# A change to a kernel

A Trainium2 kernel in Tile for eight cores. Each change is traced through the code before it is run; then its result is given, and at the end why.

## The reference

~~~python
import numpy as np
import jax
import jax.numpy as jnp
def _softmax(x, axis=-1):
    return jax.nn.softmax(x, axis=axis)
def _gelu(x):
    return jax.nn.gelu(x, approximate=True)
def _silu(x):
    return jax.nn.silu(x)
def _sigmoid(x):
    return jax.nn.sigmoid(x)
def _layernorm(x, axis=-1, eps=1e-05):
    m = jnp.mean(x, axis=axis, keepdims=True)
    v = jnp.var(x, axis=axis, keepdims=True)
    return (x - m) / jnp.sqrt(v + eps)
def _scatter_add(tgt, idx, src, axis=0):
    return tgt.at[idx].add(src)
def _segment_sum(src, seg, n):
    return jax.ops.segment_sum(src, seg, n)
kernel_name = 'mk_conv_seq_d2_conv_nchw256_r2_9fb0ec'
def setup_float32(seed: int=0):
    np.random.seed(seed)
    _w = jnp.asarray
    def _rec_inputs():
        import jax
        import jax.numpy as jnp
        _gk = jax.random.key(0)
        x = 7.22e-05 + 1 * jax.random.normal(jax.random.fold_in(_gk, 1), (8, 128, 32, 32), jnp.float32)
        return x
    x = _rec_inputs()
    def _L0_conv_setup():
        import jax, jax.numpy as jnp
        import numpy as np
        C = 128
        C_BAR = C // 8
        key = jax.random.key(0)
        ks = jax.random.split(key, 8)
        B, H, W = (8, 32, 32)
        s = lambda fan_in: 1.0 / np.sqrt(fan_in)
        x = jax.random.normal(ks[0], (B, C, H, W), dtype=jnp.float32)
        Wf = jax.random.normal(ks[1], (C_BAR, C), dtype=jnp.float32) * s(C)
        bf = jax.random.normal(ks[2], (C_BAR,), dtype=jnp.float32) * 0.01
        Wg = jax.random.normal(ks[3], (C_BAR, C), dtype=jnp.float32) * s(C)
        bg = jax.random.normal(ks[4], (C_BAR,), dtype=jnp.float32) * 0.01
        Wh = jax.random.normal(ks[5], (C, C), dtype=jnp.float32) * s(C)
        bh = jax.random.normal(ks[6], (C,), dtype=jnp.float32) * 0.01
        gamma = jnp.full((1,), 0.5, dtype=jnp.float32)
        return {'x': x, 'Wf': Wf, 'bf': bf, 'Wg': Wg, 'bg': bg, 'Wh': Wh, 'bh': bh, 'gamma': gamma}
    _L0_conv_all = _L0_conv_setup()
    _L0_conv_in = {k: v for k, v in _L0_conv_all.items() if k in ('Wf', 'bf', 'Wg', 'bg', 'Wh', 'bh', 'gamma')}
    del _L0_conv_all
    def _L1_conv_setup():
        import jax, jax.numpy as jnp
        import numpy as np
        NUM_GROUPS = 32
        NUM_FEATURES = 128
        EPS = 1e-05
        key = jax.random.key(0)
        x = jax.random.normal(key, (32, NUM_FEATURES, 32, 32), dtype=jnp.float32)
        gamma = jnp.ones((NUM_FEATURES,), jnp.float32)
        beta = jnp.zeros((NUM_FEATURES,), jnp.float32)
        return {'x': x, 'gamma': gamma, 'beta': beta}
    _L1_conv_all = _L1_conv_setup()
    _L1_conv_in = {k: v for k, v in _L1_conv_all.items() if k in ('gamma', 'beta')}
    del _L1_conv_all
    return {'x': x, 'L0_conv_Wf': _L0_conv_in['Wf'], 'L0_conv_bf': _L0_conv_in['bf'], 'L0_conv_Wg': _L0_conv_in['Wg'], 'L0_conv_bg': _L0_conv_in['bg'], 'L0_conv_Wh': _L0_conv_in['Wh'], 'L0_conv_bh': _L0_conv_in['bh'], 'L0_conv_gamma': _L0_conv_in['gamma'], 'L1_conv_gamma': _L1_conv_in['gamma'], 'L1_conv_beta': _L1_conv_in['beta']}
def reference_float32(x, L0_conv_Wf, L0_conv_bf, L0_conv_Wg, L0_conv_bg, L0_conv_Wh, L0_conv_bh, L0_conv_gamma, L1_conv_gamma, L1_conv_beta):
    import jax
    import jax.numpy as jnp
    def _L0_conv_ref(x, Wf, bf, Wg, bg, Wh, bh, gamma):
        import jax, jax.numpy as jnp
        import numpy as np
        C = 128
        C_BAR = C // 8
        B, Cc, H, W = x.shape
        N = H * W
        xf = x.reshape(B, Cc, N)
        x_f = jnp.einsum('oc,bcn->bon', Wf, xf) + bf[None, :, None]
        x_g = jnp.einsum('oc,bcn->bon', Wg, xf) + bg[None, :, None]
        x_h = jnp.einsum('oc,bcn->bon', Wh, xf) + bh[None, :, None]
        s = jnp.einsum('bci,bcj->bij', x_f, x_g)
        beta = jax.nn.softmax(s, axis=-1)
        o = jnp.einsum('bci,bij->bcj', x_h, beta).reshape(B, Cc, H, W)
        return x + gamma[0] * o
    def _L1_conv_ref(x, gamma, beta):
        import jax, jax.numpy as jnp
        import numpy as np
        NUM_GROUPS = 32
        NUM_FEATURES = 128
        EPS = 1e-05
        B, C, H, W = x.shape
        k = NUM_FEATURES // NUM_GROUPS
        x_flat = x.reshape(B, C, H * W)
        nrm = jnp.linalg.norm(x_flat, axis=2, keepdims=True)
        x_n = x_flat / jnp.maximum(nrm, 1e-12)
        cos = jnp.einsum('bcn,bdn->cd', x_n, x_n) / B
        _, idx = jax.lax.top_k(-jnp.abs(cos).T, k)
        s = x.sum(axis=(2, 3))
        sq = (x * x).sum(axis=(2, 3))
        gs = s + s[:, idx[:, 1:]].sum(axis=-1)
        gsq = sq + sq[:, idx[:, 1:]].sum(axis=-1)
        N = k * H * W
        mean = gs / N
        var = gsq / N - mean * mean
        inv = jax.lax.rsqrt(var + EPS)
        x_hat = (x - mean[:, :, None, None]) * inv[:, :, None, None]
        return gamma[None, :, None, None] * x_hat + beta[None, :, None, None]
    def _gn(v, G=32, eps=1e-05):
        B_, C_, H_, W_ = v.shape
        g = v.reshape(B_, G, C_ // G, H_, W_)
        m = jnp.mean(g, axis=(2, 3, 4), keepdims=True)
        s = jnp.var(g, axis=(2, 3, 4), keepdims=True)
        return ((g - m) / jnp.sqrt(s + eps)).reshape(v.shape)
    def _ln_c(v, eps=1e-06):
        m = jnp.mean(v, axis=1, keepdims=True)
        s = jnp.var(v, axis=1, keepdims=True)
        return (v - m) / jnp.sqrt(s + eps)
    def _ln_t(v, eps=1e-05):
        m = jnp.mean(v, axis=-1, keepdims=True)
        s = jnp.var(v, axis=-1, keepdims=True)
        return (v - m) / jnp.sqrt(s + eps)
    def _to_tokens(v):
        B_, C_, H_, W_ = v.shape
        return v.reshape(B_, C_, H_ * W_).transpose(0, 2, 1)
    def _from_tokens(t, like):
        B_, C_, H_, W_ = like.shape
        return t.transpose(0, 2, 1).reshape(B_, C_, H_, W_)
    x = _L0_conv_ref(x, L0_conv_Wf, L0_conv_bf, L0_conv_Wg, L0_conv_bg, L0_conv_Wh, L0_conv_bh, L0_conv_gamma)
    x = _L1_conv_ref(x, L1_conv_gamma, L1_conv_beta)
    return x
_drawn_inputs = setup_float32
def setup_float32(seed=0):
    import zlib
    import numpy as np
    out = dict(_drawn_inputs(seed))
    spreads = {'L1_conv_gamma': (1.0, 0.2), 'L1_conv_beta': (0.0, 0.1)}
    factors = {'L0_conv_bf': 5.102, 'L0_conv_bg': 8.0, 'L0_conv_bh': 3.777}
    for name, (base, spread) in spreads.items():
        noise = np.random.default_rng([zlib.crc32(name.encode()), seed]).standard_normal(out[name].shape)
        drawn = base * np.exp(spread * noise) if base else spread * noise
        out[name] = jnp.asarray(drawn.astype(out[name].dtype))
    for name, factor in factors.items():
        out[name] = (out[name] * factor).astype(out[name].dtype)
    return out
def setup_inputs():
    return {k: jnp.asarray(v).astype(jnp.bfloat16) for k, v in setup_float32(0).items()}
def reference(**inputs):
    out = reference_float32(**{k: v.astype(jnp.float32) for k, v in inputs.items()})
    return jax.tree.map(lambda v: v.astype(jnp.bfloat16), out)
~~~

## The kernel

This version passes the check below.

~~~python
from concourse import mybir
from concourse.masks import make_identity
F32 = mybir.dt.float32
BF16 = mybir.dt.bfloat16
F16 = mybir.dt.float16
ALU = mybir.AluOpType
AF = mybir.ActivationFunctionType
AX = mybir.AxisListType
NB, C, N = 8, 128, 1024
CB = 16
NCH = 8
GROUPS = [list(range(8))]
def input_shard_spec():
    return {"x": (("core_a", "core_b", "hbm"), None, None, None)}
def kernel(tc, ins, outs):
    nc = tc.nc
    out = outs[0]
    x = ins["x"][0].rearrange("c h w -> c (h w)")
    outv = out.rearrange("b c h w -> c b (h w)")
    with (
        tc.sbuf_pool(name="const", bufs=1) as cp,
        tc.sbuf_pool(name="work", bufs=1) as wp,
        tc.sbuf_pool(name="p", bufs=3) as pp,
        tc.sbuf_pool(name="small", bufs=3) as sp,
    ):
        x_sb = wp.tile([C, N], BF16, name="x_sb")
        wf = cp.tile([CB, C], BF16, name="wf")
        wg = cp.tile([CB, C], BF16, name="wg")
        wh = cp.tile([C, C], BF16, name="wh")
        bf = cp.tile([CB, 1], BF16, name="bf")
        bh = cp.tile([1, C], BF16, name="bh")
        gam = cp.tile([C, 1], BF16, name="gam")
        g1 = cp.tile([C, 1], BF16, name="g1")
        b1 = cp.tile([C, 1], BF16, name="b1")
        nc.sync.dma_start(out=x_sb[:, 0:512], in_=x[:, 0:512])
        nc.scalar.dma_start(out=wf[:], in_=ins["L0_conv_Wf"][:, :])
        nc.scalar.dma_start(out=wg[:], in_=ins["L0_conv_Wg"][:, :])
        nc.sync.dma_start(out=x_sb[:, 512:1024], in_=x[:, 512:1024])
        nc.scalar.dma_start(out=wh[:], in_=ins["L0_conv_Wh"][:, :])
        nc.gpsimd.dma_start(out=bf[:], in_=ins["L0_conv_bf"][:].unsqueeze(1))
        nc.gpsimd.dma_start(out=bh[:], in_=ins["L0_conv_bh"][:].unsqueeze(0))
        nc.gpsimd.dma_start(out=gam[:], in_=ins["L0_conv_gamma"][:].unsqueeze(0).to_broadcast([C, 1]))
        nc.gpsimd.dma_start(out=g1[:], in_=ins["L1_conv_gamma"][:].unsqueeze(1))
        nc.gpsimd.dma_start(out=b1[:], in_=ins["L1_conv_beta"][:].unsqueeze(1))
        gamf = cp.tile([C, 1], F32, name="gamf")
        nc.vector.tensor_copy(out=gamf[:], in_=gam[:])
        ident = cp.tile([C, C], BF16, name="ident")
        make_identity(nc, ident[:])
        ident16 = cp.tile([C, C], F16, name="ident16")
        nc.vector.tensor_copy(out=ident16[:], in_=ident[:])
        identf = cp.tile([C, C], F32, name="identf")
        nc.vector.tensor_copy(out=identf[:], in_=ident[:])
        iota3 = cp.tile([C, 3, C], F32, name="iota3")
        nc.gpsimd.iota(iota3[:], pattern=[[0, 3], [1, C]], base=0, channel_multiplier=0, allow_small_or_imprecise_dtypes=True)
        ones = cp.tile([1, C], BF16, name="ones")
        nc.vector.memset(ones[:], 1.0)
        half = cp.tile([C, 1], F32, name="half")
        nc.gpsimd.memset(half[:], -0.5)
        eps = cp.tile([C, 1], F32, name="eps")
        nc.gpsimd.memset(eps[:], 1e-5)
        yT = wp.tile([C, NCH, C + 1], BF16, name="yT")
        nc.gpsimd.memset(yT[:, :, C : C + 1], 1.0)
        y_all = wp.tile([C, NB, N], BF16, name="y_all")
        cs_all = wp.tile([C, NB, 66], F32, name="cs_all")
        A = cp.tile([C, C], BF16, name="A")
        bv = cp.tile([C, 1], F32, name="bv")
        whT = cp.tile([C, C], BF16, name="whT")
        v = wp.tile([C, N], BF16, name="v")
        hT = wp.tile([C, NCH, C], F32, name="hT")
        y_bf = wp.tile([C, N], BF16, name="y_bf")
        with (
            tc.psum_pool(name="ps_y", bufs=1) as psy,
            tc.psum_pool(name="ps_s", bufs=3) as pss,
        ):
            pre = pss.tile([C, 1024], F32, name="s")
            nc.tensor.matmul(pre[:, 0:C], lhsT=wf[:], rhs=wg[:], start=True, stop=True)
            nc.tensor.matmul(pre[:, 512 : 512 + 1], lhsT=wg[:], rhs=bf[:], start=True, stop=True)
            nc.vector.tensor_copy(out=A[:], in_=pre[:, 0:C])
            nc.vector.tensor_copy(out=bv[:], in_=pre[:, 512:513])
            pre2 = pss.tile([C, 2048], BF16, name="s")
            nc.tensor.transpose(pre2[:, 0:C], wh[:], ident[:])
            nc.vector.tensor_copy(out=whT[:], in_=pre2[:, 0:C])
            vp = pss.tile([C, 1024], F32, name="s")
            for h in range(2):
                sl = slice(h * 512, h * 512 + 512)
                nc.tensor.matmul(vp[:, sl], lhsT=A[:], rhs=x_sb[:, sl], start=True, stop=True)
            nc.vector.tensor_scalar(out=v[:, 0:512], in0=vp[:, 0:512], scalar1=bv[:, 0:1], scalar2=None, op0=ALU.add)
            nc.scalar.activation(v[:, 512:1024], vp[:, 512:1024], AF.Identity, bias=bv[:, 0:1])
            y_ps = psy.tile([C, N], F32, name="y_ps")
            for h in range(2):
                sl = slice(h * 512, h * 512 + 512)
                nc.tensor.matmul(y_ps[:, sl], lhsT=ident[:], rhs=x_sb[:, sl], start=True, stop=False)
            def scores(i):
                s = pss.tile([C, 1024], F32, name="s")
                for h in range(2):
                    sl = slice(h * 512, h * 512 + 512)
                    nc.tensor.matmul(s[:, sl], lhsT=v[:, i * 128 : i * 128 + 128], rhs=x_sb[:, sl], start=True, stop=True)
                return s
            s_cur = scores(0)
            hp = pss.tile([C, 1024], F32, name="s")
            for i in range(NCH):
                o = hp[:, i * 128 : i * 128 + 128]
                nc.tensor.matmul(o, lhsT=ones[:], rhs=bh[:], start=True, stop=False, skip_group_check=True)
                nc.tensor.matmul(o, lhsT=x_sb[:, i * 128 : i * 128 + 128], rhs=whT[:], start=False, stop=True, skip_group_check=True)
            nc.scalar.activation(hT[:].rearrange("p a b -> p (a b)"), hp[:], AF.Copy, scale=gamf[:, 0:1])
            for i in range(NCH):
                s_next = scores(i + 1) if i + 1 < NCH else None
                nm = sp.tile([C, 1], F32, name="nm")
                nc.vector.tensor_reduce(out=nm[:], in_=s_cur[:], axis=AX.X, op=ALU.max, negate=True)
                P = pp.tile([C, N], BF16, name="P")
                rs = sp.tile([C, 1], F32, name="rs")
                nc.scalar.activation(P[:], s_cur[:], AF.Exp, bias=nm[:, 0:1], accum_out=rs[:])
                rr = sp.tile([C, 1], F32, name="rr")
                nc.vector.reciprocal(rr[:], rs[:])
                hn = sp.tile([C, C], BF16, name="hn")
                nc.vector.tensor_scalar(out=hn[:], in0=hT[:, i, :], scalar1=rr[:, 0:1], scalar2=None, op0=ALU.mult)
                for h in range(2):
                    sl = slice(h * 512, h * 512 + 512)
                    nc.tensor.matmul(y_ps[:, sl], lhsT=hn[:], rhs=P[:, sl], start=False, stop=(i == NCH - 1))
                s_cur = s_next
            nc.vector.tensor_copy(out=y_bf[:, 0:512], in_=y_ps[:, 0:512])
            nc.scalar.copy(y_bf[:, 512:1024], y_ps[:, 512:1024])
        with (
            tc.psum_pool(name="ps_t", bufs=2) as pst,
            tc.psum_pool(name="ps_g", bufs=1) as psg,
        ):
            for q in range(2):
                tp = pst.tile([C, 4, C], BF16, name="tp")
                for k in range(4):
                    j = q * 4 + k
                    nc.tensor.transpose(tp[:, k, :], y_bf[:, j * 128 : j * 128 + 128], ident[:])
                if q == 0:
                    nc.vector.tensor_copy(out=yT[:, 0:4, 0:C], in_=tp[:])
                else:
                    nc.scalar.copy(yT[:, 4:8, 0:C], tp[:])
            G = psg.tile([C, C + 1], F32, name="G")
            for j in range(NCH):
                nc.tensor.matmul(G[:], lhsT=yT[:, j, 0:C], rhs=yT[:, j, :], start=(j == 0), stop=(j == NCH - 1))
            cs = wp.tile([C, 66], F32, name="cs")
            Gs = wp.tile([C, C], F32, name="Gs")
            junk = wp.tile([C, C], F32, name="junk")
            sq = wp.tile([C, 1], F32, name="sq")
            nc.scalar.copy(cs[:, 64:65], G[:, C : C + 1])
            nc.vector.scalar_tensor_tensor(out=junk[:], in0=G[:, 0:C], scalar=1.0, in1=identf[:], op0=ALU.mult, op1=ALU.mult, accum_out=cs[:, 65:66])
            nc.scalar.copy(Gs[:], G[:, 0:C])
            nc.gpsimd.tensor_scalar(out=sq[:], in0=cs[:, 65:66], scalar1=1e-24, scalar2=None, op0=ALU.max)
            r = wp.tile([C, 1], F32, name="r")
            nc.gpsimd.tensor_tensor(out=r[:], in0=sq[:], in1=half[:], op=ALU.pow)
            D = wp.tile([C, C], F32, name="D")
            nc.vector.tensor_scalar(out=D[:], in0=identf[:], scalar1=r[:, 0:1], scalar2=None, op0=ALU.mult)
            GD = psg.tile([C, C], F32, name="GD")
            nc.tensor.matmul(GD[:], lhsT=Gs[:], rhs=D[:], start=True, stop=True)
            nc.vector.tensor_scalar(out=cs[:, 0:64].bitcast(F16), in0=GD[:], scalar1=r[:, 0:1], scalar2=None, op0=ALU.mult)
            with tc.collective(replica_groups=GROUPS, shared_outs=[cs_all[:], y_all[:]], sems=2) as cc:
                i1 = cc.remote_dma_broadcast_einops(cs_all[:], cs[:], remote_sem=cc.sems[0], repeat="R p f -> S p R f")
                i2 = cc.remote_dma_broadcast_einops(y_all[:], y_bf[:], remote_sem=cc.sems[1], repeat="R p f -> S p R f")
                cc.wait_inc(cc.sems[0], i1, acquire=[cs_all[:]])
                cc.wait_inc(cc.sems[1], i2, acquire=[y_all[:]])
            CC = psg.tile([C, C], F32, name="CC")
            for b in range(NB):
                nc.tensor.matmul(CC[:], lhsT=ident16[:], rhs=cs_all[:, b, 0:64].bitcast(F16), start=(b == 0), stop=(b == NB - 1))
            na = wp.tile([C, C], F32, name="na")
            nc.vector.tensor_scalar(out=na[:].bitcast(mybir.dt.int32), in0=CC[:].bitcast(mybir.dt.int32), scalar1=-2147483648, scalar2=None, op0=ALU.bitwise_or)
            m8 = wp.tile([C, 8], F32, name="m8")
            nc.vector.max(out=m8[:], in_=na[:])
            ix = wp.tile([C, 8], mybir.dt.uint32, name="ix")
            nc.vector.max_index(out=ix[:], in_max=m8[:], in_values=na[:])
            ixf = wp.tile([C, 8], F32, name="ixf")
            nc.vector.tensor_copy(out=ixf[:], in_=ix[:])
            oh = wp.tile([C, 3, C], BF16, name="oh")
            nc.vector.tensor_tensor(out=oh[:], in0=iota3[:], in1=ixf[:, 1:4].unsqueeze(2).to_broadcast([C, 3, C]), op=ALU.is_equal)
            MT = psg.tile([C, C], F32, name="MT")
            nc.tensor.matmul(MT[:], lhsT=ident[:], rhs=ident[:], start=True, stop=False)
            for k in range(3):
                nc.tensor.matmul(MT[:], lhsT=oh[:, k, :], rhs=ident[:], start=False, stop=(k == 2))
            MTs = wp.tile([C, C], F32, name="MTs")
            nc.vector.tensor_scalar(out=MTs[:], in0=MT[:], scalar1=1.0 / 4096.0, scalar2=None, op0=ALU.mult)
            gs = psg.tile([C, 2, NB], F32, name="gs")
            nc.tensor.matmul(gs[:], lhsT=MTs[:], rhs=cs_all[:, :, 64:66].rearrange("p b t -> p t b"), start=True, stop=True)
            mean = wp.tile([C, NB], F32, name="mean")
            msq = wp.tile([C, NB], F32, name="msq")
            var = wp.tile([C, NB], F32, name="var")
            a = wp.tile([C, NB], F32, name="a")
            d = wp.tile([C, NB], F32, name="d")
            nc.scalar.activation(msq[:], gs[:, 0, :], AF.Square)
            nc.vector.tensor_copy(out=mean[:], in_=gs[:, 0, :])
            nc.vector.tensor_tensor(out=var[:], in0=gs[:, 1, :], in1=msq[:], op=ALU.subtract)
            nc.scalar.activation(var[:], var[:], AF.Sqrt, bias=eps[:, 0:1])
            nc.vector.reciprocal(a[:], var[:])
            nc.vector.tensor_scalar(out=a[:], in0=a[:], scalar1=g1[:, 0:1], scalar2=None, op0=ALU.mult)
            nc.vector.scalar_tensor_tensor(out=d[:], in0=mean[:], scalar=-1.0, in1=a[:], op0=ALU.mult, op1=ALU.mult)
            nc.vector.tensor_scalar(out=d[:], in0=d[:], scalar1=b1[:, 0:1], scalar2=None, op0=ALU.add)
            o_sb = wp.tile([C, NB, N], BF16, name="o_sb")
            for b in range(NB):
                nc.vector.tensor_scalar(out=o_sb[:, b, :], in0=y_all[:, b, :], scalar1=a[:, b : b + 1], scalar2=d[:, b : b + 1], op0=ALU.mult, op1=ALU.add)
                eng = nc.sync if b % 2 == 0 else nc.scalar
                eng.dma_start(out=outv[:, b, :], in_=o_sb[:, b, :])
~~~

## The check

Each version is built for the chip and then run in the instruction-level simulator with its race detector on. The run must end, and the outputs must be finite and agree with the reference within bounds. A version can fail by a data race, a semaphore race, a deadlock, NaN or inf, wrong values, a read of memory that it has not written, or a refusal by the build. The simulator fills memory that was never written with NaN and refuses most reads of bytes that still belong to an earlier tile. Tile gives a tile its slot at its first write; tiles of one tag take their slots in the order in which the code first writes them, while other ready work may be reordered; a deadlock over slots is found when the kernel is built.

## Change 1, to the kernel above

~~~diff
--- before.py
+++ after.py
@@ -1,8 +1,12 @@
 from concourse import mybir
 from concourse.masks import make_identity
+from concourse.libnrt import ArmIdentity
+from concourse.kernels.custom_comms.operand import get_peer_info
 F32 = mybir.dt.float32
 BF16 = mybir.dt.bfloat16
 F16 = mybir.dt.float16
+I32 = mybir.dt.int32
+U32 = mybir.dt.uint32
 ALU = mybir.AluOpType
 AF = mybir.ActivationFunctionType
 AX = mybir.AxisListType
@@ -10,18 +14,37 @@
 CB = 16
 NCH = 8
 GROUPS = [list(range(8))]
+CHIP_NODE = 128
+Z_LO, Z_HI = 1e-25, 1e25
 def input_shard_spec():
     return {"x": (("core_a", "core_b", "hbm"), None, None, None)}
+def _routes():
+    pa = {}
+    for k in range(CHIP_NODE):
+        arm = ArmIdentity(k, n=CHIP_NODE)
+        pa[arm.logical] = arm.pa
+    routes = {}
+    for src, p in pa.items():
+        routes[src] = get_peer_info(p, pa[src - src % 8])
+    counts = {
+        sum(bin(routes[base + r].peer_dma_mask).count("1") for r in range(1, 8))
+        for base in range(0, CHIP_NODE, 8)
+    }
+    assert len(counts) == 1
+    return routes, counts.pop()
 def kernel(tc, ins, outs):
     nc = tc.nc
     out = outs[0]
     x = ins["x"][0].rearrange("c h w -> c (h w)")
     outv = out.rearrange("b c h w -> c b (h w)")
+    routes, arrivals = _routes()
     with (
         tc.sbuf_pool(name="const", bufs=1) as cp,
         tc.sbuf_pool(name="work", bufs=1) as wp,
         tc.sbuf_pool(name="p", bufs=3) as pp,
         tc.sbuf_pool(name="small", bufs=3) as sp,
+        tc.psum_pool(name="ps_s", bufs=2) as pss,
+        tc.psum_pool(name="ps_1", bufs=1) as ps1,
     ):
         x_sb = wp.tile([C, N], BF16, name="x_sb")
         wf = cp.tile([CB, C], BF16, name="wf")
@@ -32,166 +55,194 @@
         gam = cp.tile([C, 1], BF16, name="gam")
         g1 = cp.tile([C, 1], BF16, name="g1")
         b1 = cp.tile([C, 1], BF16, name="b1")
+        nc.sync.dma_start(out=wf[:], in_=ins["L0_conv_Wf"][:, :])
+        nc.scalar.dma_start(out=wg[:], in_=ins["L0_conv_Wg"][:, :])
+        nc.gpsimd.dma_start(out=bf[:], in_=ins["L0_conv_bf"][:].unsqueeze(1))
         nc.sync.dma_start(out=x_sb[:, 0:512], in_=x[:, 0:512])
-        nc.scalar.dma_start(out=wf[:], in_=ins["L0_conv_Wf"][:, :])
-        nc.scalar.dma_start(out=wg[:], in_=ins["L0_conv_Wg"][:, :])
-        nc.sync.dma_start(out=x_sb[:, 512:1024], in_=x[:, 512:1024])
-        nc.scalar.dma_start(out=wh[:], in_=ins["L0_conv_Wh"][:, :])
-        nc.gpsimd.dma_start(out=bf[:], in_=ins["L0_conv_bf"][:].unsqueeze(1))
-        nc.gpsimd.dma_start(out=bh[:], in_=ins["L0_conv_bh"][:].unsqueeze(0))
-        nc.gpsimd.dma_start(out=gam[:], in_=ins["L0_conv_gamma"][:].unsqueeze(0).to_broadcast([C, 1]))
-        nc.gpsimd.dma_start(out=g1[:], in_=ins["L1_conv_gamma"][:].unsqueeze(1))
-        nc.gpsimd.dma_start(out=b1[:], in_=ins["L1_conv_beta"][:].unsqueeze(1))
-        gamf = cp.tile([C, 1], F32, name="gamf")
-        nc.vector.tensor_copy(out=gamf[:], in_=gam[:])
+        nc.scalar.dma_start(out=x_sb[:, 512:1024], in_=x[:, 512:1024])
+        nc.sync.dma_start(out=wh[:], in_=ins["L0_conv_Wh"][:, :])
+        nc.sync.dma_start(out=bh[:], in_=ins["L0_conv_bh"][:].unsqueeze(0))
+        nc.scalar.dma_start(out=gam[:], in_=ins["L0_conv_gamma"][:].unsqueeze(0).to_broadcast([C, 1]))
         ident = cp.tile([C, C], BF16, name="ident")
         make_identity(nc, ident[:])
-        ident16 = cp.tile([C, C], F16, name="ident16")
-        nc.vector.tensor_copy(out=ident16[:], in_=ident[:])
-        identf = cp.tile([C, C], F32, name="identf")
-        nc.vector.tensor_copy(out=identf[:], in_=ident[:])
-        iota3 = cp.tile([C, 3, C], F32, name="iota3")
-        nc.gpsimd.iota(iota3[:], pattern=[[0, 3], [1, C]], base=0, channel_multiplier=0, allow_small_or_imprecise_dtypes=True)
         ones = cp.tile([1, C], BF16, name="ones")
         nc.vector.memset(ones[:], 1.0)
-        half = cp.tile([C, 1], F32, name="half")
-        nc.gpsimd.memset(half[:], -0.5)
+        onesf = cp.tile([C, C], F32, name="onesf")
+        nc.vector.memset(onesf[:], 1.0)
         eps = cp.tile([C, 1], F32, name="eps")
-        nc.gpsimd.memset(eps[:], 1e-5)
-        yT = wp.tile([C, NCH, C + 1], BF16, name="yT")
-        nc.gpsimd.memset(yT[:, :, C : C + 1], 1.0)
+        nc.vector.memset(eps[:], 1e-5)
+        warm = cp.tile([C, 512], BF16, name="warm")
+        nc.vector.memset(warm[:], 0.0)
+        dum = cp.tile([C, 1], F32, name="dum")
+        nc.scalar.activation(dum[:], eps[:], AF.Ln, bias=eps[:, 0:1])
+        nc.scalar.activation(dum[:], eps[:], AF.Exp)
+        pid = nc.partition_id()
         y_all = wp.tile([C, NB, N], BF16, name="y_all")
         cs_all = wp.tile([C, NB, 66], F32, name="cs_all")
         A = cp.tile([C, C], BF16, name="A")
         bv = cp.tile([C, 1], F32, name="bv")
         whT = cp.tile([C, C], BF16, name="whT")
+        gamf = cp.tile([C, 1], F32, name="gamf")
         v = wp.tile([C, N], BF16, name="v")
-        hT = wp.tile([C, NCH, C], F32, name="hT")
+        yT = wp.tile([C, NCH, C + 1], BF16, name="yT")
         y_bf = wp.tile([C, N], BF16, name="y_bf")
-        with (
-            tc.psum_pool(name="ps_y", bufs=1) as psy,
-            tc.psum_pool(name="ps_s", bufs=3) as pss,
-        ):
-            pre = pss.tile([C, 1024], F32, name="s")
-            nc.tensor.matmul(pre[:, 0:C], lhsT=wf[:], rhs=wg[:], start=True, stop=True)
-            nc.tensor.matmul(pre[:, 512 : 512 + 1], lhsT=wg[:], rhs=bf[:], start=True, stop=True)
-            nc.vector.tensor_copy(out=A[:], in_=pre[:, 0:C])
-            nc.vector.tensor_copy(out=bv[:], in_=pre[:, 512:513])
-            pre2 = pss.tile([C, 2048], BF16, name="s")
-            nc.tensor.transpose(pre2[:, 0:C], wh[:], ident[:])
-            nc.vector.tensor_copy(out=whT[:], in_=pre2[:, 0:C])
-            vp = pss.tile([C, 1024], F32, name="s")
+        cs = wp.tile([C, 66], F32, name="cs")
+        zs = wp.tile([C, NCH], F32, name="zs")
+        ident16 = cp.tile([C, C], F16, name="ident16")
+        identf = cp.tile([C, C], F32, name="identf")
+        iota3 = cp.tile([C, 3, C], F32, name="iota3")
+        warm_ps = ps1.tile([C, 512], F32, name="hp0")
+        for _ in range(7):
+            nc.tensor.matmul(warm_ps[:], lhsT=warm[:, 0:C], rhs=warm[:], start=True, stop=True)
+        pre = pss.tile([C, 1024], F32, name="s")
+        nc.tensor.matmul(pre[:, 0:C], lhsT=wf[:], rhs=wg[:], start=True, stop=True)
+        nc.vector.tensor_copy(out=A[:], in_=pre[:, 0:C])
+        nc.tensor.matmul(pre[:, 512:513], lhsT=wg[:], rhs=bf[:], start=True, stop=True)
+        nc.vector.tensor_copy(out=bv[:], in_=pre[:, 512:513])
+        vp = pss.tile([C, 1024], F32, name="s")
+        for h in range(2):
+            sl = slice(h * 512, h * 512 + 512)
+            nc.tensor.matmul(vp[:, sl], lhsT=A[:], rhs=x_sb[:, sl], start=True, stop=True)
+        nc.vector.tensor_scalar(out=v[:, 0:128], in0=vp[:, 0:128], scalar1=bv[:, 0:1], scalar2=None, op0=ALU.add)
+        nc.vector.tensor_scalar(out=v[:, 128:512], in0=vp[:, 128:512], scalar1=bv[:, 0:1], scalar2=None, op0=ALU.add)
+        nc.scalar.activation(v[:, 512:1024], vp[:, 512:1024], AF.Identity, bias=bv[:, 0:1])
+        def scores(i):
+            s = pss.tile([C, 1024], F32, name="s")
             for h in range(2):
                 sl = slice(h * 512, h * 512 + 512)
-                nc.tensor.matmul(vp[:, sl], lhsT=A[:], rhs=x_sb[:, sl], start=True, stop=True)
-            nc.vector.tensor_scalar(out=v[:, 0:512], in0=vp[:, 0:512], scalar1=bv[:, 0:1], scalar2=None, op0=ALU.add)
-            nc.scalar.activation(v[:, 512:1024], vp[:, 512:1024], AF.Identity, bias=bv[:, 0:1])
-            y_ps = psy.tile([C, N], F32, name="y_ps")
-            for h in range(2):
-                sl = slice(h * 512, h * 512 + 512)
-                nc.tensor.matmul(y_ps[:, sl], lhsT=ident[:], rhs=x_sb[:, sl], start=True, stop=False)
-            def scores(i):
-                s = pss.tile([C, 1024], F32, name="s")
-                for h in range(2):
-                    sl = slice(h * 512, h * 512 + 512)
-                    nc.tensor.matmul(s[:, sl], lhsT=v[:, i * 128 : i * 128 + 128], rhs=x_sb[:, sl], start=True, stop=True)
-                return s
+                nc.tensor.matmul(s[:, sl], lhsT=v[:, i * 128 : i * 128 + 128], rhs=x_sb[:, sl], start=True, stop=True)
+            return s
+        hps = []
+        def values():
+            wt = ps1.tile([C, 1024], BF16, name="yTa")
+            nc.tensor.transpose(wt[:, 0:C], wh[:], ident[:])
+            nc.vector.tensor_copy(out=whT[:], in_=wt[:, 0:C])
+            nc.vector.tensor_copy(out=gamf[:], in_=gam[:])
+            for q in range(2):
+                hp = ps1.tile([C, 4, C], F32, name=f"hp{q}")
+                hps.append(hp)
+                for k in range(4):
+                    i = q * 4 + k
+                    nc.tensor.matmul(hp[:, k, :], lhsT=ones[:], rhs=bh[:], start=True, stop=False, skip_group_check=True)
+                    nc.tensor.matmul(hp[:, k, :], lhsT=x_sb[:, i * 128 : i * 128 + 128], rhs=whT[:], start=False, stop=True, skip_group_check=True)
+        def attend(safe):
+            ys = None
             s_cur = scores(0)
-            hp = pss.tile([C, 1024], F32, name="s")
-            for i in range(NCH):
-                o = hp[:, i * 128 : i * 128 + 128]
-                nc.tensor.matmul(o, lhsT=ones[:], rhs=bh[:], start=True, stop=False, skip_group_check=True)
-                nc.tensor.matmul(o, lhsT=x_sb[:, i * 128 : i * 128 + 128], rhs=whT[:], start=False, stop=True, skip_group_check=True)
-            nc.scalar.activation(hT[:].rearrange("p a b -> p (a b)"), hp[:], AF.Copy, scale=gamf[:, 0:1])
+            if not hps:
+                values()
             for i in range(NCH):
                 s_next = scores(i + 1) if i + 1 < NCH else None
-                nm = sp.tile([C, 1], F32, name="nm")
-                nc.vector.tensor_reduce(out=nm[:], in_=s_cur[:], axis=AX.X, op=ALU.max, negate=True)
                 P = pp.tile([C, N], BF16, name="P")
-                rs = sp.tile([C, 1], F32, name="rs")
-                nc.scalar.activation(P[:], s_cur[:], AF.Exp, bias=nm[:, 0:1], accum_out=rs[:])
+                if safe:
+                    nm = sp.tile([C, 1], F32, name="nm")
+                    nc.vector.tensor_reduce(out=nm[:], in_=s_cur[:], axis=AX.X, op=ALU.max, negate=True)
+                    nc.scalar.activation(P[:], s_cur[:], AF.Exp, bias=nm[:, 0:1], accum_out=zs[:, i : i + 1])
+                else:
+                    nc.scalar.activation(P[:], s_cur[:], AF.Exp, accum_out=zs[:, i : i + 1])
+                if ys is None:
+                    ys = [ps1.tile([C, 4, C], F32, name=n) for n in ("yTa", "yTb")]
+                    for j in range(NCH):
+                        nc.tensor.matmul(ys[j // 4][:, j % 4, :], lhsT=x_sb[:, j * 128 : j * 128 + 128], rhs=ident[:], start=True, stop=False, skip_group_check=True)
                 rr = sp.tile([C, 1], F32, name="rr")
-                nc.vector.reciprocal(rr[:], rs[:])
+                nc.vector.reciprocal(rr[:], zs[:, i : i + 1])
                 hn = sp.tile([C, C], BF16, name="hn")
-                nc.vector.tensor_scalar(out=hn[:], in0=hT[:, i, :], scalar1=rr[:, 0:1], scalar2=None, op0=ALU.mult)
-                for h in range(2):
-                    sl = slice(h * 512, h * 512 + 512)
-                    nc.tensor.matmul(y_ps[:, sl], lhsT=hn[:], rhs=P[:, sl], start=False, stop=(i == NCH - 1))
+                nc.vector.tensor_scalar(out=hn[:], in0=hps[i // 4][:, i % 4, :], scalar1=rr[:, 0:1], scalar2=gamf[:, 0:1], op0=ALU.mult, op1=ALU.mult)
+                for j in range(NCH):
+                    nc.tensor.matmul(ys[j // 4][:, j % 4, :], lhsT=P[:, j * 128 : j * 128 + 128], rhs=hn[:], start=False, stop=(i == NCH - 1), skip_group_check=True)
                 s_cur = s_next
-            nc.vector.tensor_copy(out=y_bf[:, 0:512], in_=y_ps[:, 0:512])
-            nc.scalar.copy(y_bf[:, 512:1024], y_ps[:, 512:1024])
-        with (
-            tc.psum_pool(name="ps_t", bufs=2) as pst,
-            tc.psum_pool(name="ps_g", bufs=1) as psg,
-        ):
-            for q in range(2):
-                tp = pst.tile([C, 4, C], BF16, name="tp")
-                for k in range(4):
-                    j = q * 4 + k
-                    nc.tensor.transpose(tp[:, k, :], y_bf[:, j * 128 : j * 128 + 128], ident[:])
-                if q == 0:
-                    nc.vector.tensor_copy(out=yT[:, 0:4, 0:C], in_=tp[:])
+            nc.vector.tensor_copy(out=yT[:, 0:4, 0:C], in_=ys[0][:])
+            nc.scalar.copy(yT[:, 4:8, 0:C], ys[1][:])
+            G = pss.tile([C, 1024], F32, name="s")
+            for j in range(NCH):
+                nc.tensor.matmul(G[:, 0 : C + 1], lhsT=yT[:, j, 0:C], rhs=yT[:, j, :], start=(j == 0), stop=(j == NCH - 1))
+            tp = ps1.tile([C, 1024], BF16, name="yTa")
+            tq = ps1.tile([C, 1024], BF16, name="yTb")
+            for j in range(NCH):
+                t = tp if j < 4 else tq
+                nc.tensor.transpose(t[:, (j % 4) * 128 : (j % 4) * 128 + 128], yT[:, j, 0:C], ident[:])
+            dg = wp.tile([C, C], F32, name="dg")
+            nc.vector.scalar_tensor_tensor(out=dg[:], in0=G[:, 0:C], scalar=1e-24, in1=identf[:], op0=ALU.max, op1=ALU.mult, accum_out=cs[:, 65:66])
+            sqb = pss.tile([C, 1024], F32, name="s")
+            nc.tensor.matmul(sqb[:, 0:C], lhsT=onesf[:], rhs=dg[:], start=True, stop=True)
+            rc = wp.tile([C, 1], F32, name="rc")
+            nc.scalar.activation(rc[:], cs[:, 65:66], AF.Ln)
+            nc.scalar.activation(rc[:], rc[:], AF.Exp, scale=-0.5)
+            rb = wp.tile([C, C], F32, name="rb")
+            nc.scalar.activation(rb[:], sqb[:, 0:C], AF.Ln)
+            nc.scalar.activation(rb[:], rb[:], AF.Exp, scale=-0.5)
+            nc.vector.scalar_tensor_tensor(out=cs[:, 0:64].bitcast(F16), in0=G[:, 0:C], scalar=rc[:, 0:1], in1=rb[:], op0=ALU.mult, op1=ALU.mult)
+            nc.vector.tensor_copy(out=cs[:, 64:65], in_=G[:, C : C + 1])
+            nc.vector.tensor_copy(out=y_bf[:, 0:512], in_=tp[:, 0:512])
+            nc.scalar.copy(y_bf[:, 512:1024], tq[:, 0:512])
+        nc.vector.tensor_copy(out=ident16[:], in_=ident[:])
+        nc.vector.tensor_copy(out=identf[:], in_=ident[:])
+        nc.gpsimd.iota(iota3[:], pattern=[[0, 3], [1, C]], base=0, channel_multiplier=0, allow_small_or_imprecise_dtypes=True)
+        nc.vector.memset(yT[:, :, C : C + 1], 1.0)
+        nc.gpsimd.dma_start(out=g1[:], in_=ins["L1_conv_gamma"][:].unsqueeze(1))
+        nc.gpsimd.dma_start(out=b1[:], in_=ins["L1_conv_beta"][:].unsqueeze(1))
+        attend(False)
+        lo = wp.tile([C, NCH], F32, name="lo")
+        cnt = wp.tile([C, 1], F32, name="cnt")
+        flag = wp.tile([1, 1], I32, name="flag")
+        nc.vector.tensor_scalar(out=lo[:], in0=zs[:], scalar1=Z_LO, scalar2=None, op0=ALU.is_ge)
+        nc.vector.scalar_tensor_tensor(out=lo[:], in0=zs[:], scalar=Z_HI, in1=lo[:], op0=ALU.is_le, op1=ALU.mult, accum_out=cnt[:])
+        fl = pss.tile([C, 1024], F32, name="s")
+        nc.tensor.matmul(fl[0:1, 0:1], lhsT=onesf[:, 0:1], rhs=cnt[:], start=True, stop=True)
+        nc.vector.tensor_copy(out=flag[:], in_=fl[0:1, 0:1])
+        good = nc.values_load(flag[0:1, 0:1], min_val=0, max_val=C * NCH)
+        with tc.If(good < C * NCH):
+            attend(True)
+        with tc.collective(replica_groups=GROUPS, shared_outs=[cs_all[:], y_all[:]], sems=2) as cc:
+            for arm in tc.SwitchCoreId([mybir.EngineType.Pool], n=CHIP_NODE):
+                r = arm.logical % 8
+                to = routes[arm.logical]
+                how = dict(pid=to.peer_pid, routing_id=to.peer_routing_id, dma_engine_mask=to.peer_dma_mask)
+                if r == 0:
+                    cc.wait_entry_barrier(synchronizes=[])
                 else:
-                    nc.scalar.copy(yT[:, 4:8, 0:C], tp[:])
-            G = psg.tile([C, C + 1], F32, name="G")
-            for j in range(NCH):
-                nc.tensor.matmul(G[:], lhsT=yT[:, j, 0:C], rhs=yT[:, j, :], start=(j == 0), stop=(j == NCH - 1))
-            cs = wp.tile([C, 66], F32, name="cs")
-            Gs = wp.tile([C, C], F32, name="Gs")
-            junk = wp.tile([C, C], F32, name="junk")
-            sq = wp.tile([C, 1], F32, name="sq")
-            nc.scalar.copy(cs[:, 64:65], G[:, C : C + 1])
-            nc.vector.scalar_tensor_tensor(out=junk[:], in0=G[:, 0:C], scalar=1.0, in1=identf[:], op0=ALU.mult, op1=ALU.mult, accum_out=cs[:, 65:66])
-            nc.scalar.copy(Gs[:], G[:, 0:C])
-            nc.gpsimd.tensor_scalar(out=sq[:], in0=cs[:, 65:66], scalar1=1e-24, scalar2=None, op0=ALU.max)
-            r = wp.tile([C, 1], F32, name="r")
-            nc.gpsimd.tensor_tensor(out=r[:], in0=sq[:], in1=half[:], op=ALU.pow)
-            D = wp.tile([C, C], F32, name="D")
-            nc.vector.tensor_scalar(out=D[:], in0=identf[:], scalar1=r[:, 0:1], scalar2=None, op0=ALU.mult)
-            GD = psg.tile([C, C], F32, name="GD")
-            nc.tensor.matmul(GD[:], lhsT=Gs[:], rhs=D[:], start=True, stop=True)
-            nc.vector.tensor_scalar(out=cs[:, 0:64].bitcast(F16), in0=GD[:], scalar1=r[:, 0:1], scalar2=None, op0=ALU.mult)
-            with tc.collective(replica_groups=GROUPS, shared_outs=[cs_all[:], y_all[:]], sems=2) as cc:
-                i1 = cc.remote_dma_broadcast_einops(cs_all[:], cs[:], remote_sem=cc.sems[0], repeat="R p f -> S p R f")
-                i2 = cc.remote_dma_broadcast_einops(y_all[:], y_bf[:], remote_sem=cc.sems[1], repeat="R p f -> S p R f")
-                cc.wait_inc(cc.sems[0], i1, acquire=[cs_all[:]])
-                cc.wait_inc(cc.sems[1], i2, acquire=[y_all[:]])
-            CC = psg.tile([C, C], F32, name="CC")
-            for b in range(NB):
-                nc.tensor.matmul(CC[:], lhsT=ident16[:], rhs=cs_all[:, b, 0:64].bitcast(F16), start=(b == 0), stop=(b == NB - 1))
-            na = wp.tile([C, C], F32, name="na")
-            nc.vector.tensor_scalar(out=na[:].bitcast(mybir.dt.int32), in0=CC[:].bitcast(mybir.dt.int32), scalar1=-2147483648, scalar2=None, op0=ALU.bitwise_or)
-            m8 = wp.tile([C, 8], F32, name="m8")
-            nc.vector.max(out=m8[:], in_=na[:])
-            ix = wp.tile([C, 8], mybir.dt.uint32, name="ix")
-            nc.vector.max_index(out=ix[:], in_max=m8[:], in_values=na[:])
-            ixf = wp.tile([C, 8], F32, name="ixf")
-            nc.vector.tensor_copy(out=ixf[:], in_=ix[:])
-            oh = wp.tile([C, 3, C], BF16, name="oh")
-            nc.vector.tensor_tensor(out=oh[:], in0=iota3[:], in1=ixf[:, 1:4].unsqueeze(2).to_broadcast([C, 3, C]), op=ALU.is_equal)
-            MT = psg.tile([C, C], F32, name="MT")
-            nc.tensor.matmul(MT[:], lhsT=ident[:], rhs=ident[:], start=True, stop=False)
-            for k in range(3):
-                nc.tensor.matmul(MT[:], lhsT=oh[:, k, :], rhs=ident[:], start=False, stop=(k == 2))
-            MTs = wp.tile([C, C], F32, name="MTs")
-            nc.vector.tensor_scalar(out=MTs[:], in0=MT[:], scalar1=1.0 / 4096.0, scalar2=None, op0=ALU.mult)
-            gs = psg.tile([C, 2, NB], F32, name="gs")
-            nc.tensor.matmul(gs[:], lhsT=MTs[:], rhs=cs_all[:, :, 64:66].rearrange("p b t -> p t b"), start=True, stop=True)
-            mean = wp.tile([C, NB], F32, name="mean")
-            msq = wp.tile([C, NB], F32, name="msq")
-            var = wp.tile([C, NB], F32, name="var")
-            a = wp.tile([C, NB], F32, name="a")
-            d = wp.tile([C, NB], F32, name="d")
-            nc.scalar.activation(msq[:], gs[:, 0, :], AF.Square)
-            nc.vector.tensor_copy(out=mean[:], in_=gs[:, 0, :])
-            nc.vector.tensor_tensor(out=var[:], in0=gs[:, 1, :], in1=msq[:], op=ALU.subtract)
-            nc.scalar.activation(var[:], var[:], AF.Sqrt, bias=eps[:, 0:1])
-            nc.vector.reciprocal(a[:], var[:])
-            nc.vector.tensor_scalar(out=a[:], in0=a[:], scalar1=g1[:, 0:1], scalar2=None, op0=ALU.mult)
-            nc.vector.scalar_tensor_tensor(out=d[:], in0=mean[:], scalar=-1.0, in1=a[:], op0=ALU.mult, op1=ALU.mult)
-            nc.vector.tensor_scalar(out=d[:], in0=d[:], scalar1=b1[:, 0:1], scalar2=None, op0=ALU.add)
-            o_sb = wp.tile([C, NB, N], BF16, name="o_sb")
-            for b in range(NB):
-                nc.vector.tensor_scalar(out=o_sb[:, b, :], in0=y_all[:, b, :], scalar1=a[:, b : b + 1], scalar2=d[:, b : b + 1], op0=ALU.mult, op1=ALU.add)
-                eng = nc.sync if b % 2 == 0 else nc.scalar
-                eng.dma_start(out=outv[:, b, :], in_=o_sb[:, b, :])
+                    cc.remote_dma(cs_all[:, r, :], cs[:], remote_sem=cc.sems[0], **how)
+                    cc.remote_dma(y_all[:, r, :], y_bf[:], remote_sem=cc.sems[1], **how)
+            with tc.If(pid == 0):
+                cc.wait_inc(cc.sems[0], arrivals, acquire=[cs_all[:]])
+                cc.wait_inc(cc.sems[1], arrivals, acquire=[y_all[:]])
+                nc.vector.tensor_copy(out=cs_all[:, 0, :], in_=cs[:])
+                CC = pss.tile([C, 1024], F32, name="s")
+                for b in range(NB):
+                    src = cs if b == 0 else cs_all[:, b, :]
+                    nc.tensor.matmul(CC[:, 0:C], lhsT=ident16[:], rhs=src[:, 0:64].bitcast(F16), start=(b == 0), stop=(b == NB - 1))
+                na = wp.tile([C, C], F32, name="na")
+                nc.vector.tensor_scalar(out=na[:].bitcast(I32), in0=CC[:, 0:C].bitcast(I32), scalar1=-2147483648, scalar2=None, op0=ALU.bitwise_or)
+                m8 = wp.tile([C, 8], F32, name="m8")
+                nc.vector.max(out=m8[:], in_=na[:])
+                ix = wp.tile([C, 8], U32, name="ix")
+                nc.vector.max_index(out=ix[:], in_max=m8[:], in_values=na[:])
+                oh = wp.tile([C, 3, C], BF16, name="oh")
+                nc.vector.tensor_tensor(out=oh[:], in0=iota3[:], in1=ix[:, 1:4].unsqueeze(2).to_broadcast([C, 3, C]), op=ALU.is_equal)
+                MT = pss.tile([C, 1024], F32, name="s")
+                nc.tensor.matmul(MT[:, 0:C], lhsT=ident[:], rhs=ident[:], start=True, stop=False)
+                for k in range(3):
+                    nc.tensor.matmul(MT[:, 0:C], lhsT=oh[:, k, :], rhs=ident[:], start=False, stop=(k == 2))
+                MTs = wp.tile([C, C], F32, name="MTs")
+                nc.vector.tensor_scalar(out=MTs[:], in0=MT[:, 0:C], scalar1=1.0 / 4096.0, scalar2=None, op0=ALU.mult)
+                gs = pss.tile([C, 1024], F32, name="s")
+                nc.tensor.matmul(gs[:, 0:16], lhsT=MTs[:], rhs=cs_all[:, :, 64:66].rearrange("p b t -> p t b"), start=True, stop=True)
+                msq = wp.tile([C, NB], F32, name="msq")
+                var = wp.tile([C, NB], F32, name="var")
+                nm1 = wp.tile([C, NB], F32, name="nm1")
+                rstd = wp.tile([C, NB], F32, name="rstd")
+                a = wp.tile([C, NB], F32, name="a")
+                d = wp.tile([C, NB], F32, name="d")
+                nc.scalar.activation(msq[:], gs[:, 0:8], AF.Square)
+                nc.vector.tensor_tensor(out=var[:], in0=gs[:, 8:16], in1=msq[:], op=ALU.subtract)
+                nc.vector.tensor_scalar(out=nm1[:], in0=gs[:, 0:8], scalar1=g1[:, 0:1], scalar2=-1.0, op0=ALU.mult, op1=ALU.mult)
+                nc.scalar.activation(var[:], var[:], AF.Ln, bias=eps[:, 0:1])
+                nc.scalar.activation(rstd[:], var[:], AF.Exp, scale=-0.5)
+                nc.vector.tensor_tensor(out=d[:], in0=nm1[:], in1=rstd[:], op=ALU.mult)
+                nc.vector.tensor_scalar(out=d[:], in0=d[:], scalar1=b1[:, 0:1], scalar2=None, op0=ALU.add)
+                nc.vector.tensor_scalar(out=a[:], in0=rstd[:], scalar1=g1[:, 0:1], scalar2=None, op0=ALU.mult)
+                o_sb = wp.tile([C, NB, N], BF16, name="o_sb")
+                for b in range(NB):
+                    src = y_bf[:] if b == 0 else y_all[:, b, :]
+                    nc.vector.tensor_scalar(out=o_sb[:, b, :], in0=src, scalar1=a[:, b : b + 1], scalar2=d[:, b : b + 1], op0=ALU.mult, op1=ALU.add)
+                    eng = nc.sync if b % 2 == 0 else nc.scalar
+                    eng.dma_start(out=outv[:, b, :], in_=o_sb[:, b, :])
~~~

### Trace

1. The hunks, in order.
 - Imports and constants: `ArmIdentity`, `get_peer_info`, `I32`, `U32`, `CHIP_NODE`, `Z_LO, Z_HI`, and `_routes()`, which yields a table and one `arrivals` count.
 - Pools: PSUM pools become `pss` (tag "s", 2 slots) and `ps1` (tags hp0, hp1, yTa, yTb, 1 slot each), open for the whole kernel.
 - Loads: reordered over queues; `g1`, `b1` moved later. New `onesf`, `warm`, `dum`; `half` removed.
 - Start: seven warm matmuls into "hp0"; `pre`, `vp` as before; `whT` and `gamf` move into `values()`.
 - Attention: `attend(safe)` builds the transposed result in `ys` (yTa, yTb), copies it to `yT`, forms `G`, `dg`, `sqb`, `rc`, `rb`, `cs`, and transposes back into `y_bf`.
 - Range test on `zs`, `flag`, and `tc.If(good < C * NCH)` with `attend(True)`.
 - Collective: per-core `remote_dma` to one root; the tail runs under `tc.If(pid == 0)`.

2. PSUM space. Each "s" tile is 1024 × 4 = 4096 bytes per partition, two banks; two slots take 4 banks. `warm_ps` is 512 × 4 = 2048 bytes, `hp{q}` is 4 × 128 × 4 = 2048, `ys` the same, `wt`, `tp`, `tq` are 1024 × 2 = 2048. The four tags of `ps1` take 4 banks. The total is 8 of 8, so it fits exactly.

3. Do the slots deadlock? Tag yTa is first written by `wt`, then `ys[0]`, then `tp`. `wt` is last read by the copy to `whT`; `ys[0]` is last read by the copy to `yT[:, 0:4, 0:C]`, which precedes `tp` in the code. Tag hp0 goes from `warm_ps`, which has no reader, to `hps[0]`. Tag "s": pre, vp, s0, s1, s2 and so on. At trip i=0 s0 and s1 are live; at i=1 `scores(2)` needs s0, whose only reader is the exp of trip 0. At i=7 `s_next` is None. Then `G` and `sqb` take the two slots; `fl` follows after both are read. Nothing waits on its own successor.

4. Operands of the first part. `A` and `bv` read different banks of `pre` (columns 0 and 512). `v[:, 0:128]` and `v[:, 128:512]` together cover the old range. `dum` is written from `eps`, which has been set. `ident16`, `identf`, `iota3` and the ones column of `yT` are written before `attend(False)` in the code. Every read name has an earlier writer.

5. `values()`: are several groups in one bank safe? For `hp`, trip k issues `ones`/`bh` with `start=True`, and immediately the `whT` matmul with `start=False` into the same columns. The Trainium skill's PSUM page states that a starting matmul clears the written bits of the whole 2 KiB bank on the quadrants it writes, but not data. At k=1 the bits of k=0's columns are cleared, but that group is already complete and nothing more is added to it. The data stays. `hp` holds correct values.

6. `ys`: the same question with the order changed. The lines are:
 `for j in range(NCH):`
 `nc.tensor.matmul(ys[j // 4][:, j % 4, :], lhsT=x_sb[...], rhs=ident[:], start=True, stop=False, skip_group_check=True)`
 and then, per trip i,
 `nc.tensor.matmul(ys[j // 4][:, j % 4, :], lhsT=P[...], rhs=hn[:], start=False, ...)`.
 Each `ys` tile is one bank of 512 fp32 columns, and each matmul writes all 128 partitions, so all four quadrants.
 - j=0 starts: bits of columns 0–127 set, data is the x block 0.
 - j=1 starts: all bits of the bank cleared, then 128–255 set.
 - j=2 starts: cleared, then 256–383 set.
 - j=3 starts: cleared, then 384–511 set. Only block 3 keeps its bits.
 - j=4 to 7 repeat this in the other bank; only block 7 keeps its bits.

7. First attention trip, i=0. j=0 with `start=False` finds bits clear on columns 0–127, so it overwrites x block 0 with the attention term and sets the bits. j=1 and j=2 do the same. j=3 finds its bits set and adds. In the second bank j=4, 5 and 6 overwrite and j=7 adds. At i=1, i=4 and i=7 all bits are set and every matmul adds, so the sums over i are complete. The end result is y = x + γ·o only for token blocks 3 and 7, and γ·o alone for blocks 0, 1, 2, 4, 5, 6.

8. Could something restore x? The engine order is not in doubt: the PSUM page says matmuls start and complete in program order, and the starts all stand under `if ys is None:` before the first `P` matmul. Even if the scheduler moved other ready work, an attention matmul must follow its own block's start. Interleaving block by block would not help fully: a later start in the bank would clear an earlier block's bits, and its trip i=1 would then overwrite. The passing kernel avoided this because its `y_ps` halves lay in two banks, one open group each. `skip_group_check=True` names the group check as skipped, so no printed line makes that check stop the version here.

9. x has unit spread, and γ·o is 0.5 times an attention-weighted sum of h. Losing x on 768 of 1024 tokens changes `y_bf`, `G`, the selected channels, the mean and variance, and the output itself. The values stay finite: `P` and `zs` are unaffected, and `G`'s diagonal is positive.

10. The norms. `dg` is max(G, 1e-24) times the identity, with the row sum into `cs[:, 65:66]`; `sqb` by `onesf` spreads the diagonal along columns; `rc` and `rb` are exp(-0.5·ln). The product gives the cosines. Algebraically this matches the former `r` scaling. `G` is the only PSUM tensor input in the two vector instructions, the other being SBUF, so the one-PSUM-input rule is met.

11. Range test. `lo` is 1 for zs ≥ 1e-25, multiplied by zs ≤ 1e25, summed in `cnt`, and summed over partitions by `onesf`. The good count is 1024 = `C * NCH`, so the `If` is not taken. Scores are dot products of 16 terms of about unit size, so the unshifted exp should stay far inside these bounds. `attend(True)` would start `ys` anew and carry the same fault.

12. Collective. Core r sends to `cs_all[:, r, :]` and `y_all[:, r, :]` for r ≥ 1, and each semaphore expects `arrivals`. Slot 0 of `cs_all` is written by the copy from `cs` before `gs` reads it, and `y_all[:, 0, :]` is never read since `src` is `y_bf`. How `wait_entry_barrier` and `get_peer_info` treat the masks is not in the printed lines; no printed line shows a mismatch.

13. The tail. `oh` compares fp32 `iota3` with the uint32 `ix`; the VectorE page says integers are converted to fp32, exact for indices below 128. The `Ln`/`Exp` reciprocal root equals the old formula, and `nm1` carries γ and −1 so d = −mean·γ·rstd + β.

14. Weighing. The only fault shown is in steps 6 to 8, certain on every schedule: four accumulation groups open in one bank, each with its own start, lose the residual on six blocks of eight. The unseen collective machinery is a lesser risk that may fail differently. The forecast is finite but wrong values.

Verdict before the run: it gives wrong values (chance of passing: 10 in 100).

### Result

The version gave wrong values.

~~~text
AssertionError: relative error 9.260589e-01 > 2e-2
assert 0.926058945385895 < 0.02
~~~

## Trying a fix

Steps 6 and 7 found it: each `start=True` in the `ys` loop clears its neighbours' bits, costing six blocks their x, hence 9.260589e-01 against 2e-2. One start per bank supplies the cure; `hp` gets the same rule.

~~~diff
--- before.py
+++ after.py
@@ -124,5 +124,5 @@
                 for k in range(4):
                     i = q * 4 + k
-                    nc.tensor.matmul(hp[:, k, :], lhsT=ones[:], rhs=bh[:], start=True, stop=False, skip_group_check=True)
+                    nc.tensor.matmul(hp[:, k, :], lhsT=ones[:], rhs=bh[:], start=(k == 0), stop=False, skip_group_check=True)
                     nc.tensor.matmul(hp[:, k, :], lhsT=x_sb[:, i * 128 : i * 128 + 128], rhs=whT[:], start=False, stop=True, skip_group_check=True)
         def attend(safe):
@@ -143,5 +143,5 @@
                     ys = [ps1.tile([C, 4, C], F32, name=n) for n in ("yTa", "yTb")]
                     for j in range(NCH):
-                        nc.tensor.matmul(ys[j // 4][:, j % 4, :], lhsT=x_sb[:, j * 128 : j * 128 + 128], rhs=ident[:], start=True, stop=False, skip_group_check=True)
+                        nc.tensor.matmul(ys[j // 4][:, j % 4, :], lhsT=x_sb[:, j * 128 : j * 128 + 128], rhs=ident[:], start=(j % 4 == 0), stop=False, skip_group_check=True)
                 rr = sp.tile([C, 1], F32, name="rr")
                 nc.vector.reciprocal(rr[:], zs[:, i : i + 1])
~~~

The start at j=0 or j=4 clears its bank; the next three blocks find clear bits, overwrite and set them, so every attention matmul adds onto x. The `hp` blocks behave alike. Space and slots stay the same. The new dependence is that the starting matmul runs first in its bank, as it stands in code order. A smaller error in the peer slots or the norms may have been hidden, but the size of the old error fits the lost residual. Chance of passing: 84 in 100.

The patched version passed the check.

The pass confirms that losing the residual was the one fault the check could see. The starts are cured and nothing of the change is given up: no wait or copy is added. The `hp` hunk was not tested alone, so its need is not proven; in code order those groups were already closed before the next start. The patched version was not run on a chip.

## Why change 1 failed

The deciding rule is on the Trainium skill's PSUM page: a starting matmul clears the written bits, not the data, of the whole bank on the quadrants it writes, and a later non-starting matmul overwrites where the bit is clear. The same page reports such lost sums measured on trn2 without an error, so a chip would be harmed too. Before the change each half of `y_ps` had a bank and one open group to itself.

The trace in hindsight. The verdict before the run was right, and steps 6 and 7 decided it by following the bits through j=0 to 7 and then the first attention trip. Step 5 holds in code order: every `hp` group ends before the next start. `start=(k == 0)` gives the same values there and would also keep them if a `ones` matmul were placed ahead of an earlier block's `whT` matmul.

Step 8's contrast with the passing kernel holds as well. Step 12 left the barrier and the masks open, since they rest on unprinted lines; the patched version keeps that collective unchanged, and its pass settles the doubt for the simulator only.

To carry over. When an accumulator is re-laid so that several open groups share one PSUM bank and quadrant, follow the written bits through every start and every later accumulating matmul. A start there is safe only while no group in that bank and quadrant holds a partial sum that a later matmul must add to. With groups on disjoint columns, giving the start only to the first matmul issued there is one way to meet this.
